# A change to a kernel

A Trainium2 kernel in Tile. Each change is traced through the code before it is run; then its result is given, and at the end why.

## The inputs

From the reference program:

~~~python
kernel_name = 'mk_gnn_resnorm_d1_gnn_r16_466f2a'
~~~

The reference program's inputs, by name, type and shape:

~~~text
x: float32 [3125, 128]
src: int32 [100000]
dst: int32 [100000]
edge_type_5: int32 [100000]
L0_gnn_W_Q: float32 [5, 8, 128, 16]
L0_gnn_W_K: float32 [5, 8, 128, 16]
L0_gnn_W_V: float32 [5, 8, 128, 16]
L0_gnn_attn_bias: float32 [5, 8]
L0_gnn_out_proj_w: float32 [128, 128]
L0_gnn_out_proj_b: float32 [128]
L0_gnn_ln_gamma: float32 [128]
L0_gnn_ln_beta: float32 [128]
~~~

## The kernel

This version passes the check below. Parts that the changes do not touch are left out, as marked.

~~~python
from contextlib import ExitStack
import concourse.bass as bass
import concourse.tile as tile
from concourse import mybir
from concourse._compat import with_exitstack
from concourse.masks import make_identity
F32 = mybir.dt.float32
BF16 = mybir.dt.bfloat16
I32 = mybir.dt.int32
AF = mybir.ActivationFunctionType
ALU = mybir.AluOpType
AX = mybir.AxisListType
PSUM = bass.MemoryType.PSUM
DRAM = bass.MemoryType.DRAM
P = 128
N = 3125
NT = 25
NP = NT * P
R = 5
HEADS = 8
HD = 16
H = 128
E = 100000
C = 782
EP = P * C
NROW = R * NP
QW = H + HEADS
KVW = 2 * H
SW = H + 2 * HEADS
J = 34
NG = C // J
LN_EPS = 1e-5
BIG = 1e30
NEG4 = -4e9
GE = 512
T = GE // P
NGR = -(-E // GE)
HG = 99
HR = NGR - HG
G3 = 3
STEPS = [G3] * ((NGR - 4) // G3) + [2, 2]
NST = len(STEPS)
G0 = [sum(STEPS[:k]) for k in range(NST + 1)]
AT = [(k, i) for k in range(NST) for i in range(STEPS[k])]
WN = 25
WR = WN * R
RH = 3
QN = 8
QR = QN * R
NTILE = -(-E // P)
LANES = R * HEADS
L3 = G3 * LANES
SEG = 64
WIDE = GE + 2 * SEG
MW = WIDE + 1
PADS = GE - SEG - (E - (NGR - 1) * GE) + (2 * HG - NGR) * (GE - SEG)
PW = H + HEADS
FAR = 4000
AHEAD = 3
KVB = 6
KVA = 3
SHUT = -(2.0 ** 126)
# ... lines 63 to 79 left out
):
    nc = tc.nc
    flag = ctx.enter_context(tc.tile_pool(name="flag", bufs=1))
    n_bad_i = flag.tile([1, 1], I32, name="n_bad_i")
# ... lines 84 to 89 left out
    with tc.If(n_bad > 0):
        general_path(
            tc, x, src, dst, edge_type, w_q, w_k, w_v, attn_bias, out_w, out_b, gamma, beta, out
        )
assert G0[-1] == NGR
def slack(b):
    n = min(P * b, N)
    e = E * n / N
    return int(5.0 * max(e * (1 - e / E), 0.0) ** 0.5) + 16 if 0 < n < N else 0
def full_at(b):
    last = P * E // N * (b + 1) + slack(b + 1)
    return -(-min(E, last) // GE) - 1 if b < NT - 1 else NGR - 1
def block_of(g):
    return min(
        b for b in range(NT)
        if b == NT - 1 or P * E // N * (b + 1) - slack(b + 1) >= min(E, (g + 1) * GE)
    )
def windowed_path(
    tc, n_bad_i, x, src, dst, edge_type, w_q, w_k, w_v, attn_bias, out_w, out_b, gamma, beta, out
):
    nc = tc.nc
    ctx = ExitStack()
    const = ctx.enter_context(tc.tile_pool(name="const", bufs=1))
    dram = ctx.enter_context(tc.tile_pool(name="dram", bufs=1, space=DRAM))
    kv_d = dram.tile([((NT - 1) * P + 64) * R, KVW], F32, name="kv_d")
    q_d = dram.tile([NP * R * 3, H], BF16, name="q_d")
    key_d = dram.tile([NGR, GE], BF16, name="key_d")
    msk_d = dram.tile([NGR, MW], BF16, name="msk_d")
    def keep(name, shape, dt=F32):
        return const.tile(shape, dt, name=name)
    idx = keep("idx", [P, T, NGR], I32)
    nkey = keep("nkey", [P, T, NGR])
    over = keep("over", [P, NGR, R])
# ... lines 123 to 132 left out
    def kv_tile(i):
        pool = ctx.enter_context(tc.tile_pool(name=f"kvp{i}", bufs=1))
        return pool.tile([P, T * G3, KVW], F32, name=f"kv{i}")
    early = [kv_tile(i) for i in range(KVA)]
    pre = ExitStack()
    load = pre.enter_context(tc.tile_pool(name="load", bufs=1))
    pps = pre.enter_context(tc.tile_pool(name="pps", bufs=1, space=PSUM))
    work = pre.enter_context(tc.tile_pool(name="work", bufs=2))
# ... lines 141 to 143 left out
    xn = keep("xn", [P, NT, H])
    nc.vector.memset(xn[:, NT - 1, :], 0.0)
    fr = load.tile([1, NGR * T], I32, name="fr")
    nc.vector.memset(fr[:, NTILE:], 0)
    wn = load.tile([2 * R * HEADS, H * HD], F32, name="wn")
    wnq = load.tile([R * HEADS, H * HD], F32, name="wnq")
    def load_x(c0, c1):
        nc.sync.dma_start(
            xn[:, c0:c1, :], x[c0 * P : c1 * P].rearrange("(i p) h -> p i h", p=P)
        )
# ... lines 154 to 168 left out
    def load_rows(name, a, pad):
        t = load.tile([HG, 2, GE], I32, name=name)
        nc.vector.memset(t[:, 1, :], pad)
        nc.sync.dma_start(t[:, 0, :], a[: HG * GE].rearrange("(g i) -> g i", i=GE))
        nc.sync.dma_start(
            t[: HR - 1, 1, :], a[HG * GE : (NGR - 1) * GE].rearrange("(g i) -> g i", i=GE)
        )
        rest = E - (NGR - 1) * GE
        nc.gpsimd.dma_start(
            t[HR - 1 : HR, 1, :rest], a[(NGR - 1) * GE :].rearrange("(g i) -> g i", g=1)
        )
        return t
    mid = SEG + 1
    dst_w = load.tile([HG, 2, mid + GE + SEG], I32, name="dst_w")
    nc.vector.memset(dst_w[:, 1, :], FAR)
    nc.vector.memset(dst_w[:, 0, :mid], -1)
    def rows_of(first, n):
        return bass.AP(
            tensor=dst.tensor, offset=dst.offset + first * GE - mid, ap=[[GE, n], [1, mid + GE + SEG]]
        )
# ... lines 189 to 193 left out
    rest = E - (NGR - 1) * GE
# ... lines 195 to 205 left out
    lr = load.tile([1, NGR], I32, name="lr")
# ... lines 207 to 212 left out
    base = load.tile([HG, 2], I32, name="base")
    def iota(name, pattern, n, base=0, mult=0, dt=F32, pool=const):
        t = pool.tile([P, n], dt, name=name)
        nc.gpsimd.iota(
            t, pattern=pattern, base=base, channel_multiplier=mult,
            allow_small_or_imprecise_dtypes=True,
        )
        return t
# ... lines 221 to 234 left out
    lo = load.tile([1, NGR], F32, name="lo")
    hi = load.tile([1, NGR], F32, name="hi")
# ... lines 237 to 244 left out
    def turn(b):
        tp = pps.tile([P, P], F32, name="tp", tag="tr", bufs=2)
        nc.tensor.transpose(tp, xn[:, b, :], ident)
        xT = work.tile([P, P], F32, name="xT", bufs=6)
        (nc.scalar.copy if b in (1, 3) else nc.vector.tensor_copy)(xT, tp)
        return xT
    xT = {b: turn(b) for b in range(4)}
    wkv = load.tile([P, R, 2, H], F32, name="wkv")
    kv_to = wkv.rearrange("h r s (k d) -> h s r k d", d=HD)
    q_to = wq.rearrange("h r (k d) -> h r k d", d=HD)
    for n, d0 in enumerate(range(0, HD, 4)):
        wp = pps.tile([P, 4, 2, R, HEADS], F32, name="wp", tag="pr", bufs=4)
# ... lines 257 to 265 left out
    def query_weights(d0):
        wp = pps.tile([P, 8, R, HEADS], F32, name="wpq", tag="wp", bufs=2)
        for d in range(8):
            nc.tensor.transpose(
                wp[:, d].rearrange("h r k -> h (r k)"), wnq[:, d0 + d :: HD],
                ident[: R * HEADS, : R * HEADS],
            )
        nc.scalar.copy(q_to[:, :, :, d0 : d0 + 8], wp.rearrange("h d r k -> h r k d"))
    frf = load.tile([1, NGR], F32, name="frf")
    gap = load.tile([P, NGR], F32, name="gap")
    def begins():
        nc.vector.tensor_copy(frf, fr[:, ::T])
        nc.vector.tensor_copy(first, fr[:, ::T])
        nc.vector.tensor_scalar_mul(first15, fr, float(R * 3))
        fp = pps.tile([P, NGR], F32, name="fp", tag="tr", bufs=2)
        nc.tensor.matmul(fp, ones[0:1, :], frf, start=True, stop=True)
        firsts = load.tile([P, NGR], F32, name="firsts")
        nc.vector.tensor_copy(firsts, fp)
        nc.vector.memset(gap[:, 0:1], 0.0)
        nc.vector.tensor_tensor(
            gap[:, 1:], firsts[:, 1:], firsts[:, : NGR - 1], op=ALU.subtract
        )
    def spills():
        nc.vector.scalar_tensor_tensor(
            gap[:, 1:], gap[:, 1:], float(R), nkey[:, T - 1, : NGR - 1],
            op0=ALU.mult, op1=ALU.add,
        )
        nc.vector.tensor_tensor(
            over,
            gap[:, :, None].to_broadcast([P, NGR, R]),
            nrel[:, None, :].to_broadcast([P, NGR, R]),
            op=ALU.is_equal,
        )
    row_in = keep("row_in", [P, 1])
    gather_heads = keep("gather_heads", [P, G3, HEADS])
    def lanes():
        third = load.tile([P, 2], I32, name="third")
# ... lines 303 to 315 left out
    def table(b, xT):
        n_ = P if b < NT - 1 else 64
        kvs = work.tile([P, R * 2, H], F32, name="kvs", bufs=3)
        wf = wkv.rearrange("h r s c -> h (r s) c")
        for n, (c0, c1) in enumerate(((0, 4), (4, 8), (8, 10))):
            pr = pps.tile([P, 4, H], F32, name="pr", tag="pr", bufs=4)
# ... lines 322 to 332 left out
    kvrow = load.tile([HG, 2, GE], F32, name="kvrow")
    keyr = load.tile([HG, 2, GE], F32, name="keyr")
    near = load.tile([HG, 2, T], F32, name="near")
    typr = load.tile([HG, 2, GE], F32, name="typr")
    def keys_a():
        nc.vector.tensor_copy(base, dst_r[:, :, 0])
        basef = load.tile([HG, 2], F32, name="basef")
        nc.vector.tensor_copy(basef, base)
        for s in range(2):
            nc.vector.tensor_scalar(
                keyr[:, s, :], dst_r[:, s, :], basef[:, s : s + 1], float(R),
                op0=ALU.subtract, op1=ALU.mult,
            )
        nc.vector.tensor_copy(near, keyr[:, :, ::P])
    def to_rows(rows, t):
        nc.scalar.dma_start(rows[:HG, :], t[:, 0])
        for p0, p1 in ((0, HR - 1), (HR - 1, HR)):
            nc.scalar.dma_start(rows[HG + p0 : HG + p1, :], t[p0:p1, 1])
    def keys_b():
        nc.vector.tensor_tensor(keyr, keyr, typ_r, op=ALU.add)
        keyb = load.tile([HG, 2, GE], BF16, name="keyb")
        nc.vector.tensor_tensor(
            keyb.rearrange("g s (t i) -> g (s t) i", i=P),
            keyr.rearrange("g s (t i) -> g (s t) i", i=P),
            near.rearrange("g s t -> g (s t)")[:, :, None].to_broadcast([HG, 2 * T, P]),
            op=ALU.subtract,
        )
        to_rows(key_d, keyb)
    def keys_c():
        nc.vector.scalar_tensor_tensor(
            kvrow.rearrange("g s i -> g (s i)"), src_r.rearrange("g s i -> g (s i)"), float(R),
            typ_r.rearrange("g s i -> g (s i)"), op0=ALU.mult, op1=ALU.add,
        )
        nc.scalar.copy(typr, typ_r)
    msk = load.tile([HG, 2, MW], BF16, name="msk")
    def masks_a():
        nc.vector.memset(msk[:, :, WIDE:], -BIG)
        nc.vector.tensor_tensor(
            msk[:, :, :WIDE], dst_w[:, :, :WIDE], dst_w[:, :, 1 : WIDE + 1], op=ALU.not_equal
        )
    def masks_b():
        nc.vector.tensor_scalar_mul(msk[:, :, :WIDE], msk[:, :, :WIDE], -BIG)
        to_rows(msk_d, msk)
    def along(a, s, put):
        ep = pps.tile([P, T, HG], F32, name="ep", tag="wp", bufs=2)
        for t in range(T):
            nc.tensor.transpose(ep[:, t, :], a[:, s, t * P : (t + 1) * P], ident[:HG, :HG])
        n = HR if s else HG
        put(ep[:, :, :n], slice(s * HG, s * HG + n), n)
    def put_idx(ep, g, n):
        nc.vector.tensor_copy(idx[:, :, g], ep)
    def put_key(ep, g, n):
        nc.scalar.mul(nkey[:, :, g], ep, -1.0)
    def turn_types(s):
        ep = pps.tile([P, T, HG], F32, name="ep", tag="wp", bufs=2)
        for t in range(T):
            nc.tensor.transpose(ep[:, t, :], typr[:, s, t * P : (t + 1) * P], ident[:HG, :HG])
        return ep
    def put_typ(ep, s, r):
        done, g0, n = 0, s * HG, HR if s else HG
        while done < n:
            k0 = AT[g0 + done][0]
            i = STEPS[k0]
            m = min(sum(c == i for c in STEPS[k0:]), (n - done) // i)
            nc.vector.tensor_scalar(
                shut[:, k0 : k0 + m, r, : T * i].rearrange("p k (t i) -> p k t i", i=i),
                ep[:, :, done : done + m * i].rearrange("p t (k i) -> p k t i", i=i),
                float(r), SHUT, op0=ALU.not_equal, op1=ALU.mult,
            )
            done += m * i
    def sorted_rows():
        srt = load.tile([HG, 2, GE], BF16, name="srt")
        nc.vector.tensor_tensor(
            srt[:, :, : GE - 1], dst_r[:, :, : GE - 1], dst_r[:, :, 1:], op=ALU.is_gt
        )
        nc.vector.tensor_reduce(vio[:HG, 0:1], srt[:, :, : GE - 1], AX.XY, ALU.add)
    def short_rows():
        lng = load.tile([HG, 2, GE - SEG], BF16, name="lng")
        nc.vector.tensor_tensor(
            lng, dst_r[:, :, : GE - SEG], dst_r[:, :, SEG:], op=ALU.is_equal
        )
        nc.vector.tensor_reduce(vio[:HG, 1:2], lng, AX.XY, ALU.add)
    def sorted_ends():
        lrf = load.tile([1, 2, NGR], F32, name="lrf")
# ... lines 417 to 430 left out
    def short_tiles():
        spans = load.tile([HG, 2, T], F32, name="spans")
# ... lines 433 to 439 left out
        last = load.tile([1, 1], F32, name="last")
# ... lines 441 to 446 left out
    def checks():
        vp = pps.tile([P, 8], F32, name="vp", tag="tr", bufs=2)
        nc.tensor.matmul(vp, ones, vio, start=True, stop=True)
        nc.vector.tensor_reduce(vio[:, 0:1], vp, AX.X, ALU.add)
        nc.vector.tensor_scalar_add(n_bad_i, vio[0:1, 0:1], -float(PADS + 1))
    typ_ep = {}
    def types(s, rs):
        def run():
            if s not in typ_ep:
                typ_ep[s] = turn_types(s)
            for r in rs:
                put_typ(typ_ep[s], s, r)
        return run
# ... lines 460 to 489 left out
    def store_rows(b, q3):
        nc.sync.dma_start(
            q_d[b * P * R * 3 : (b + 1) * P * R * 3, :].rearrange("(p c) h -> p (c h)", c=3 * R),
            q3.rearrange("p r s h -> p (r s h)"),
        )
    first_q = 4
    tps, xts, prs = [], [], []
    for b in range(first_q):
        tp = pps.tile([P, P], F32, name="tp", tag="tr", bufs=2)
        nc.tensor.transpose(tp, xn[:, b, :], ident)
        xt = work.tile([P, P], F32, name="xT", bufs=6)
        nc.scalar.copy(xt, tp)
        q3 = work.tile([P, R, 3, H], BF16, name="q3", bufs=3)
        for c0, c1 in ((0, RH), (RH, R)):
            n_ = c1 - c0
            pr = pps.tile([P, 4, H], F32, name="pr", tag="pr", bufs=4)
            nc.tensor.matmul(pr[:, :n_], xt, wq[:, c0:c1, :], start=True, stop=True)
            nc.scalar.copy(q3[:, c0:c1, 0, :], pr[:, :n_])
            rem = work.tile([P, RH, H], F32, name="rem", bufs=2)
# ... lines 509 to 523 left out
    ow = load.tile([P, H], F32, name="ow")
# ... lines 525 to 532 left out
    op_ = pps.tile([P, P], F32, name="op_", tag="tr", bufs=2)
# ... lines 534 to 536 left out
    ps = ctx.enter_context(tc.tile_pool(name="ps", bufs=1, space=PSUM))
    kvs_ = early + [kv_tile(i) for i in range(KVA, KVB)]
    flow = ctx.enter_context(tc.tile_pool(name="flow", bufs=2))
    live = {}
    def groups(k):
        return range(G0[k], G0[k + 1]) if 0 <= k < NST else ()
    def starts(table, a, b, engine):
        _, at = nc.values_load_multi_w_load_instructions(
            table[0:1, a:b],
            engines=[engine],
            min_val=0,
            max_val=(N - 1) * (R * 3 if table is first15 else 1),
            skip_runtime_bounds_check_because="destinations are nodes",
        )
        return at
    SPE, ACTE = mybir.EngineType.SP, mybir.EngineType.Activation
    def gather(k):
        kv, n = kvs_[k % KVB], len(groups(k))
        for i, g in enumerate(groups(k)):
            for t in range(-(-min(GE, E - g * GE) // P)):
                nc.gpsimd.indirect_dma_start(
                    out=kv[:, t * n + i, :], out_offset=None, in_=kv_d[:, :],
                    in_offset=bass.IndirectOffsetOnAxis(ap=idx[:, t, g : g + 1], axis=0),
                )
    def turn_q(b):
        tp = ps.tile([P, P], F32, name="tp", tag="fin")
        nc.tensor.transpose(tp, xn[:, b, :], ident)
        live["tp", b] = tp
    def turned(b):
        live["xT", b] = xT = flow.tile([P, P], F32, name="xTq", bufs=1)
        nc.scalar.copy(xT, live.pop(("tp", b)))
    def queries(b, c0, c1):
        if c0 == 0:
            live["q3", b] = flow.tile([P, R, 3, H], BF16, name="q3", bufs=1)
        pr = ps.tile([P, c1 - c0, H], F32, name="prq", tag="fin")
        nc.tensor.matmul(pr, live["xT", b], wq[:, c0:c1, :], start=True, stop=True)
        live["pr", b, c0] = pr, live["q3", b][:, c0:c1], c1 - c0
    def first_part(b, c0):
        pr, q3, n = live["pr", b, c0]
        nc.scalar.copy(q3[:, :, 0, :], pr)
    def remainder(b, c0):
        pr, q3, n = live.pop(("pr", b, c0))
        nc.vector.tensor_tensor(pr, pr, q3[:, :, 0, :], op=ALU.subtract)
        live["rem", b, c0] = pr, q3
    def second_part(b, c0):
        rem, q3 = live["rem", b, c0]
        nc.scalar.copy(q3[:, :, 1, :], rem)
    def third_part(b, c0):
        rem, q3 = live.pop(("rem", b, c0))
        nc.vector.tensor_tensor(q3[:, :, 2, :], rem, q3[:, :, 1, :], op=ALU.subtract)
    def store_q(b):
        live.pop(("xT", b))
        store_rows(b, live.pop(("q3", b)))
    def fetch(k):
        gs = groups(k)
        n = len(gs)
        kt = flow.tile([3 * QR, G3, GE], BF16, name="kt", bufs=2)
# ... lines 594 to 597 left out
        qw = flow.tile([3 * QR, T * G3, H], BF16, name="qw", bufs=3)
# ... lines 599 to 602 left out
    def fetch_masks(k):
        n = len(groups(k))
        live["mk", k] = mk = flow.tile([L3, MW], BF16, name="mk", bufs=3)
        rows = msk_d[G0[k] : G0[k] + n]
        nc.sync.dma_start(
            mk[: n * LANES, :],
            bass.AP(tensor=rows.tensor, offset=rows.offset, ap=[[MW, n], [0, LANES], [1, MW]]),
        )
    def spot(k):
        n = len(groups(k))
        hot = flow.tile([3 * QR, G3, GE], BF16, name="hot", bufs=2)
        nc.vector.tensor_scalar(
            hot[:, :n], live.pop(("kt", k))[:, :n], row_in[: 3 * QR], None, op0=ALU.is_equal
        )
        live["hot", k] = hot
    def spread_q(k):
        hot, qw, n = live.pop(("hot", k)), live.pop(("qw", k)), len(groups(k))
        live["qe", k] = qe = ps.tile([P, T * G3, H], F32, name="qe")
        for i in range(n):
            for t in range(T):
                nc.tensor.matmul(
                    qe[:, t * n + i, :], hot[:, i, t * P : (t + 1) * P], qw[:, t * n + i, :],
                    start=True, stop=True,
                )
    def heads(a):
        return a.rearrange("p g (k d) -> p g k d", d=HD)
    def products(k):
        n = T * len(groups(k))
        kv, qe = kvs_[k % KVB], live.pop(("qe", k))
        live["prod", k] = prod = flow.tile([P, T * G3, H], F32, name="prod", bufs=1)
        nc.vector.tensor_tensor(prod[:, :n], kv[:, :n, :H], qe[:, :n], op=ALU.mult)
    def lanes_of(k):
        if ("lx", k) not in live:
            live["lx", k] = flow.tile([P, T * (G3 + 1), R, HEADS], F32, name="lx", bufs=3)
        return live["lx", k]
    def near(a, k, p, i):
        q = slice(p, p + SEG)
        nc.vector.tensor_tensor(
            a,
            live["lg", k][q, i : i + 1, :].to_broadcast([SEG, R, HEADS]),
            shut[q, k, :, i : i + 1].to_broadcast([SEG, R, HEADS]),
            op=ALU.add,
        )
    def logits(k):
        n = len(groups(k))
        lg = ps.tile([P, T * G3 * HEADS], F32, name="lg", tag="small")
        lg = live["lg", k] = lg[:, : T * n * HEADS].rearrange("p (t k) -> p t k", k=HEADS)
        nc.vector.tensor_reduce(lg, heads(live.pop(("prod", k))[:, : T * n]), AX.X, ALU.add)
        if k:
            near(lanes_of(k - 1)[:SEG, len(groups(k - 1)) + 1], k, 0, 0)
        else:
            nc.vector.memset(lanes_of(0)[P - SEG :, (T - 1) * (G3 + 1)], 0.0)
        lx = lanes_of(k)
        nc.vector.tensor_tensor(
            lx.rearrange("p (t j) r k -> p t j r k", t=T)[:, :, 1 : n + 1],
            lg[:, :, None, :].to_broadcast([P, T * n, R, HEADS]).rearrange(
                "p (t i) r k -> p t i r k", t=T
            ),
            shut[:, k, :, : T * n].rearrange("p r n -> p n r")[:, :, :, None].to_broadcast(
                [P, T * n, R, HEADS]
            ).rearrange("p (t i) r k -> p t i r k", t=T),
            op=ALU.add,
        )
        del live["lg", k]
    def pass_on(k):
        n = len(groups(k))
        if k + 1 < NST:
            nc.scalar.copy(
                lanes_of(k + 1)[P - SEG :, (T - 1) * (G3 + 1)],
                live["lx", k][P - SEG :, (T - 1) * (G3 + 1) + n],
            )
        else:
            nc.vector.memset(live["lx", k][:SEG, n + 1], 0.0)
    def turned_lanes(k, c, p, w, j):
        n = len(groups(k))
        nc.tensor.transpose(
            live["lt", k][: n * LANES, c : c + w],
            live["lx", k][p : p + w, j : j + n].rearrange("p g r k -> p (g r k)"),
            ident[p : p + w, p : p + w],
        )
    def turn_logits(k):
        live["lt", k] = ps.tile([L3, 4 * GE // 2], F32, name="lt")
        for t in range(T):
            turned_lanes(k, 2 * SEG + t * P, 0, P, t * (G3 + 1) + 1)
        turned_lanes(k, SEG, P - SEG, SEG, (T - 1) * (G3 + 1))
    def turn_next(k):
        turned_lanes(k, 2 * SEG + GE, 0, SEG, 2)
        del live["lx", k]
    def keep_logits(k):
        n = len(groups(k)) * LANES
        ls = flow.tile([L3, GE], F32, name="ls", bufs=3)
        nc.scalar.copy(ls[:n], live["lt", k][:n, 2 * SEG : 2 * SEG + GE])
        live["ls", k] = ls
    def scans(k):
        n = len(groups(k)) * LANES
        mk, lt = live.pop(("mk", k)), live["lt", k][:n, SEG : SEG + WIDE]
        nc.vector.tensor_tensor_scan(
            lt, mk[:n, :WIDE], lt, -BIG, op0=ALU.add, op1=ALU.max
        )
        nc.vector.tensor_tensor_scan(
            lt[:, ::-1], mk[:n, WIDE:0:-1], lt[:, ::-1], -BIG, op0=ALU.add, op1=ALU.max
        )
    def less_max(k):
        n = len(groups(k)) * LANES
        lt, ls = live.pop(("lt", k)), live["ls", k]
        nc.vector.scalar_tensor_tensor(
            ls[:n], lt[:n, 2 * SEG : 2 * SEG + GE], floor[:n], ls[:n],
            op0=ALU.max, op1=ALU.subtract,
        )
    def exps(k):
        n = len(groups(k)) * LANES
        ls = live["ls", k]
        nc.scalar.activation(ls[:n], ls[:n], AF.Exp, scale=-0.25)
    def turn_exps(k):
        n = len(groups(k))
        ls = live.pop(("ls", k))
        ex = ps.tile([P, T * G3, HEADS], F32, name="ex", tag="small")[:, : T * n]
        for t in range(T):
            nc.tensor.matmul(
                ex[:, t * n : (t + 1) * n], ls[: n * LANES, t * P : (t + 1) * P],
                gather_heads[: n * LANES, :n], start=True, stop=True,
            )
        live["ex", k] = ex
    def weights(k):
        n = T * len(groups(k))
        wv = flow.tile([P, T * G3, PW], F32, name="wv")
        nc.scalar.copy(wv[:, :n, H:], live["ex", k])
        live["wv", k] = wv
    def weigh(k):
        n = T * len(groups(k))
        wv, kv, ex = live["wv", k], kvs_[k % KVB], live.pop(("ex", k))
        nc.vector.tensor_tensor(
            heads(wv[:, :n, :H]), heads(kv[:, :n, H:]),
            ex[:, :, :, None].to_broadcast([P, n, HEADS, HD]), op=ALU.mult,
        )
    def places(g):
        at = flow.tile([P, T, WR], F32, name="at", bufs=5)
        for t in range(T):
            nc.scalar.activation(
                at[:, t, :], row_at[:, :WR], AF.Abs, bias=nkey[:, t, g : g + 1], scale=1.0
            )
        nc.scalar.activation(at, at, AF.Relu, bias=1.0, scale=-1.0)
        live["at", g] = at
    def sums(g):
        k, i = AT[g]
        n = len(groups(k))
        if i == 0:
            live["both", k] = ps.tile([P, G3 * (PW + HEADS)], F32, name="both")
        pp = total(k)[:, i]
        at, wv = live.pop(("at", g)), live["wv", k]
        for t in range(T):
            if g and t == T - 1:
                last, j = AT[g - 1]
                nc.tensor.matmul(
                    pp[:R], over[:, g, :], live["wv", last][:, t * len(groups(last)) + j, :],
                    start=False, stop=False,
                )
            nc.tensor.matmul(
                pp[:WR], at[:, t, :], wv[:, t * n + i, :], start=(t == 0), stop=(t == T - 1)
            )
        if i == 0:
            live.pop(("wv", k - 1), None)
    def total(k):
        return live["both", k][:, : G3 * PW].rearrange("p (g c) -> p g c", g=G3)
    def norm(k):
        n, pp = len(groups(k)), total(k)
        tot = live["both", k][:, G3 * PW :].rearrange("p (g c) -> p g c", g=G3)[:WR, :n]
        nc.vector.tensor_scalar_add(tot, pp[:WR, :n, H:PW], 1e-12)
        den = flow.tile([WR, G3, HEADS], F32, name="den", bufs=1)[:, :n]
        nc.vector.reciprocal(den, tot)
        o5 = flow.tile([WR, G3, H], F32, name="o5")
        nc.vector.tensor_tensor(
            o5[:, :n].rearrange("p g (k d) -> p g k d", d=HD),
            pp[:WR, :n, :H].rearrange("p g (k d) -> p g k d", d=HD),
            den[:, :, :, None].to_broadcast([WR, n, HEADS, HD]),
            op=ALU.mult,
        )
        live["o5", k] = o5
        live.pop(("both", k))
    def relations(k):
        o5 = live.pop(("o5", k))
        live["nodes", k] = nodes = ps.tile([P, G3, WN], F32, name="nodes", tag="fin")
        for i, g in enumerate(groups(k)):
            nc.tensor.matmul(nodes[:, i], o5[:, i], rsum[:WR], start=True, stop=True)
    def by_node(k):
        for i, f in enumerate(starts(first, G0[k], G0[k + 1], ACTE)):
            nc.scalar.copy(oT[:, bass.ds(f, WN)], live["nodes", k][:, i])
    def project(b):
        n = min(P, N - b * P)
        pj = ps.tile([P, H], F32, name="pj", tag="fin")
        nc.tensor.matmul(pj[:n], oT[:, b * P : b * P + n], out_wT, start=True, stop=False)
        nc.tensor.matmul(pj[:n], ones[0:1, :n], lift, start=False, stop=True)
        live["pj", b] = pj
    def pair():
        return flow.tile([P, 2, nc.vector.BN_AGGR_DIM], F32, name="mv", bufs=4)
    def moments(mv, h, n):
        stats = flow.tile([P, nc.vector.BN_STATS_DIM], F32, name="stats")
        nc.vector.bn_stats(stats[:n], h)
        nc.vector.bn_aggr(mv[:n], stats[:n])
    def residual(b):
        n = min(P, N - b * P)
        if ("mv", b) not in live:
            live["mv", b] = pair()
            nc.vector.memset(live["mv", b], 0.0)
        xb = xn[:, b, :]
        nc.vector.tensor_tensor(xb[:n], xb[:n], beta_t[:n], op=ALU.add)
        h = flow.tile([P, H], F32, name="h", bufs=3)
        nc.vector.tensor_tensor(h[:n], live.pop(("pj", b))[:n], xb[:n], op=ALU.add)
        moments(live["mv", b][:, 0, :], h[:n], n)
        live["h", b] = h
    def roots(b):
        sd = flow.tile([P, 2], F32, name="sd")
        nc.scalar.activation(sd, live["mv", b][:, :, 1], AF.Sqrt, bias=eps_t, scale=1.0)
        live["sd", b] = sd
    def norms(b):
        sd, mv = live.pop(("sd", b)), live.pop(("mv", b))
        nc.vector.reciprocal(sd, sd)
        if b < NT:
            n = min(P, N - b * P)
            h = live.pop(("h", b))
            nc.vector.scalar_tensor_tensor(
                h[:n], h[:n], mv[:n, 0, 0:1], gamma_t[:n], op0=ALU.subtract, op1=ALU.mult
            )
            y = flow.tile([P, H], F32, name="y")
            nc.vector.scalar_tensor_tensor(
                y[:n], h[:n], sd[:n, 0:1], xn[:n, b, :], op0=ALU.mult, op1=ALU.add
            )
            if ("mv", b + 1) not in live:
                live["mv", b + 1] = pair()
                nc.vector.memset(live["mv", b + 1], 0.0)
            nxt = live["mv", b + 1]
            moments(nxt[:, 1, :], y[:n], n)
            live["y", b] = y
        if b:
            n = min(P, N - (b - 1) * P)
            z = flow.tile([P, H], F32, name="z")
            nc.vector.tensor_scalar(
                z[:n], live.pop(("y", b - 1))[:n], mv[:n, 1, 0:1], sd[:n, 1:2],
                op0=ALU.subtract, op1=ALU.mult,
            )
            live["z", b - 1] = z
    def store_z(b):
        n = min(P, N - b * P)
        nc.sync.dma_start(out[b * P : b * P + n, :], live.pop(("z", b))[:n, :])
    done_at = {b: min(AT[full_at(b)][0] + 3, NST + 1) for b in range(NT)}
    for b in range(1, NT):
        done_at[b] = max(done_at[b], done_at[b - 1] + 1)
    done_at[NT] = done_at[NT - 1] + 1
    block_at = {k: b for b, k in done_at.items()}
# ... lines 852 to 867 left out
    spot(1)
    def take(k):
        if k + 3 < NST:
            fetch(k + 3)
        if k + 1 < NST:
            fetch_masks(k + 1)
        if block_at.get(k - 2):
            store_z(block_at[k - 2] - 1)
    def finish(k):
        if groups(k):
            norm(k)
            relations(k)
            by_node(k)
    def shares(k):
        scans(k)
        less_max(k)
        exps(k)
    def exped(k):
        turn_exps(k)
        weights(k)
    def lanes_turned(k):
        turn_logits(k)
        keep_logits(k)
    for k in range(NST - 1):
        new, old = k >= 1, bool(groups(k - 2))
        q0 = q_at.get(k)
        q, c0, c1 = (
            (q_at[k - 1], 0, RH) if k - 1 in q_at
            else (q_at[k - 2], RH, R) if k - 2 in q_at else (None, 0, 0)
        )
        done, rooted = block_at.get(k), block_at.get(k - 1)
        sum_g, place_g = list(groups(k - 2)), list(groups(k - 2))[1:]
        def place_next():
            if place_g:
                places(place_g.pop(0))
        def sum_next():
            if sum_g:
                sums(sum_g.pop(0))
# ... lines 906 to 942 left out
        sum_next()
        if done is not None:
            project(done)
        if new:
            shares(k - 1)
        take(k)
        if c0:
            store_q(q)
        if groups(k - 1):
            places(G0[k - 1])
        sum_next()
        if rooted is not None:
            norms(rooted)
        if done is not None:
            residual(done)
            roots(done)
    k = NST - 1
    done, rooted = block_at.get(k), block_at.get(k - 1)
    exped(k - 2)
    lanes_turned(k - 1)
    places(G0[k - 2] + 1)
    products(k)
    finish(k - 3)
    weigh(k - 2)
    logits(k)
    pass_on(k)
    for g in groups(k - 2)[2:]:
        places(g)
    turn_next(k - 1)
    sums(G0[k - 2])
    shares(k - 1)
    take(k)
    lanes_turned(k)
    turn_next(k)
    for g in groups(k - 2)[1:]:
        sums(g)
    shares(k)
    if rooted is not None:
        norms(rooted)
    if done is not None:
        project(done)
        residual(done)
        roots(done)
    k = NST
    done, rooted = block_at.get(k), block_at.get(k - 1)
    take(k)
    for j in (k - 2, k - 1):
        exped(j)
        weigh(j)
        for g in groups(j):
            places(g)
        finish(j - 1)
        for g in groups(j):
            sums(g)
    if done is not None:
        project(done)
        residual(done)
    if rooted is not None:
        norms(rooted)
    finish(k - 1)
    if done is not None:
        roots(done)
    ahead = [b for b in range(NT) if done_at[b] > NST]
    for b in ahead:
        project(b)
        residual(b)
    for k in range(NST + 1, done_at[NT] + 3):
        done, rooted = block_at.get(k), block_at.get(k - 1)
        if rooted is not None:
            norms(rooted)
        if done is not None:
            roots(done)
        if block_at.get(k - 2):
            store_z(block_at[k - 2] - 1)
# ... lines 1017 to 1034 left out
):
    nc = tc.nc
    const = ctx.enter_context(tc.tile_pool(name="const", bufs=1))
    dram = ctx.enter_context(tc.tile_pool(name="dram", bufs=1, space=DRAM))
    ps = ctx.enter_context(tc.tile_pool(name="ps", bufs=1, space=PSUM))
    q_tab = dram.tile([NROW + 1, QW], F32, name="q_tab")
    kv_tab = dram.tile([NROW + 1, KVW], F32, name="kv_tab")
    presorted = dram.tile([EP, 2], I32, name="presorted")
    by_pair = dram.tile([EP, 2], I32, name="by_pair")
    states = dram.tile([EP + 1, SW], F32, name="states")
    edges = ctx.enter_context(tc.tile_pool(name="edges", bufs=1))
    pay = edges.tile([P, C, 2], I32, name="pay")
    pos = edges.tile([P, C], F32, name="pos")
    pos_i = edges.tile([P, C], I32, name="pos_i")
    ones_c = edges.tile([P, C], F32, name="ones_c")
    nc.vector.memset(ones_c, 1.0)
    load_ctx = ExitStack()
    load = load_ctx.enter_context(tc.tile_pool(name="load", bufs=1))
    def load_edges(name, a, pad):
        t = load.tile([P, C], I32, name=name)
        nc.vector.memset(t, pad)
        for p0, p1 in ((0, 112), (112, 127)):
            rows = a[p0 * C : p1 * C]
            nc.sync.dma_start(t[p0:p1, :], rows.rearrange("(p c) -> p c", c=C))
        rest = E - 127 * C
        nc.sync.dma_start(t[127:128, :rest], a[127 * C : E].rearrange("(p c) -> p c", p=1))
        return t
# ... lines 1062 to 1064 left out
    x_t = const.tile([P, NT, H], F32, name="x_t")
# ... lines 1066 to 1069 left out
    ident = const.tile([P, P], F32, name="ident")
    make_identity(nc, ident)
    step_i = const.tile([P, P], I32, name="step_i")
    nc.gpsimd.iota(step_i, pattern=[[1, P]], base=0, channel_multiplier=-1)
    lane = const.tile([P, P], BF16, name="lane")
# ... lines 1075 to 1077 left out
    row0 = const.tile([P, 1], F32, name="row0")
# ... lines 1079 to 1085 left out
    before = const.tile([P, P], F32, name="before")
    nc.vector.tensor_scalar(before, step_i, 0.0, None, op0=ALU.is_gt)
    upto = const.tile([P, P], F32, name="upto")
    nc.vector.tensor_scalar(upto, step_i, 0.0, None, op0=ALU.is_ge)
    ones = const.tile([P, P], F32, name="ones")
    nc.vector.memset(ones, 1.0)
    zeros = const.tile([1, KVW], F32, name="zeros")
# ... lines 1093 to 1102 left out
    def scatter(table, group):
        for j in range(C):
            st = nc.gpsimd.indirect_dma_start(
                out=table[:, :],
                out_offset=bass.IndirectOffsetOnAxis(ap=pos_i[:, j : j + 1], axis=0),
                in_=pay[:, j, :],
                in_offset=None,
            )
            tc.declare_no_dep(st.ins, group=group, reason="every edge has a row of its own")
            tc.add_to_no_dep_group(group, st.ins)
    digit = load.tile([P, C], I32, name="digit")
    here = load.tile([P, C], F32, name="here")
    run = load.tile([P, C], F32, name="run")
    off = load.tile([P, 1], F32, name="off")
    so_far = load.tile([P, 1], F32, name="so_far")
    value = load.tile([P, 1], F32, name="value")
    def rank_by_digit(n_values):
# ... lines 1120 to 1122 left out
        with tc.For_i(0, n_values, 1):
            nc.vector.tensor_scalar(here, digit, value, None, op0=ALU.is_equal)
            nc.vector.tensor_tensor_scan(run, ones_c, here, 0.0, op0=ALU.mult, op1=ALU.add)
            both = ps.tile([P, 2], F32, name="small", tag="small", bufs=2)
# ... lines 1127 to 1142 left out
    gamma_t = const.tile([P, H], F32, name="gamma_t")
    nc.sync.dma_start(gamma_t, gamma.partition_broadcast(P))
    beta_t = const.tile([P, H], F32, name="beta_t")
    nc.sync.dma_start(beta_t, beta.partition_broadcast(P))
    out_b_t = const.tile([P, H], F32, name="out_b_t")
    nc.sync.dma_start(out_b_t, out_b.partition_broadcast(P))
    eps_t = const.tile([P, 1], F32, name="eps_t")
    nc.vector.memset(eps_t, LN_EPS)
    def transposed(in_, name):
        t = ps.tile([P, P], F32, name=name, tag="tr", bufs=2)
        nc.tensor.transpose(t, in_, ident)
        return t
    out_wT = const.tile([P, H], F32, name="out_wT")
    with tc.tile_pool(name="proj", bufs=2) as proj:
        w = proj.tile([P, 3 * R, H], F32, name="w", bufs=1)
# ... lines 1158 to 1163 left out
        bias4 = proj.tile([P, R, HEADS], F32, name="bias4", bufs=1)
        nc.scalar.dma_start(bias4, attn_bias.partition_broadcast(P))
        nc.vector.tensor_scalar_mul(bias4, bias4, 4.0)
        ow = proj.tile([P, H], F32, name="ow", bufs=1)
# ... lines 1168 to 1171 left out
        for i in range(NT):
            xT = proj.tile([P, P], F32, name="xT")
            nc.vector.tensor_copy(xT, transposed(x_t[:, i, :], "xT_ps"))
            qs = proj.tile([P, R, QW], F32, name="qs")
            kvs = proj.tile([P, R, 2, H], F32, name="kvs")
            kvf = kvs.rearrange("p r s h -> p (r s) h")
            for n, (b0, b1) in enumerate(((0, 4), (4, 7), (7, 11), (11, 15))):
                pr = ps.tile([P, 4, H], F32, name="pr", bufs=3)
# ... lines 1180 to 1192 left out
    last_i = const.tile([P, P], I32, name="last_i")
    with tc.tile_pool(name="hist", bufs=2) as hist:
        digit_i = hist.tile([P, 2, C], I32, name="digit_i", bufs=1)
        nc.vector.tensor_scalar(digit_i[:, 0, :], pay[:, :, 1], P - 1, None, op0=ALU.bitwise_and)
        nc.vector.tensor_scalar(digit_i[:, 1, :], pay[:, :, 1], 7, None, op0=ALU.arith_shift_right)
        digits = hist.tile([P, 2, C], BF16, name="digits", bufs=1)
        nc.vector.tensor_copy(digits, digit_i)
        table = ps.tile([P, P], F32, name="table", tag="acc")
        for g in range(NG):
            hot = hist.tile([P, 2, J, P], BF16, name="hot")
# ... lines 1203 to 1217 left out
        n_edges = hist.tile([P, P], F32, name="n_edges", bufs=1)
        nc.vector.tensor_copy(n_edges, table)
        ends = ps.tile([P, 2, P], F32, name="ends", tag="acc")
        nc.tensor.matmul(ends[:, 0, :], upto, n_edges, start=True, stop=True)
        nc.tensor.matmul(ends[:, 1, :], ones, n_edges, start=True, stop=True)
        first = hist.tile([P, P + 1], F32, name="first", bufs=1)
# ... lines 1224 to 1228 left out
        last = hist.tile([P, P], F32, name="last", bufs=1)
        nc.vector.tensor_tensor(last, first[:, :P], ends[:, 0, :], op=ALU.add)
        nc.vector.scalar_tensor_tensor(last, n_edges, 0.0, last, op0=ALU.is_gt, op1=ALU.mult)
        nc.vector.tensor_scalar_add(last_i, last, float(EP))
    idx = edges.tile([P, C, 2], I32, name="idx")
    nc.sync.dma_start(idx, by_pair.rearrange("(p c) w -> p c w", c=C))
    reset = edges.tile([P, C], F32, name="reset")
# ... lines 1236 to 1238 left out
    trail = const.tile([P, SW], F32, name="trail")
    state_rows = states[:EP].rearrange("(p c) w -> p c w", c=C)
    with tc.tile_pool(name="flow", bufs=2) as flow:
        old = None
        for g in range(NG):
            j0 = g * J
            q = flow.tile([P, J, QW], F32, name="q")
            kv = flow.tile([P, J, KVW], F32, name="kv")
# ... lines 1247 to 1256 left out
            st = flow.tile([P, J, SW], F32, name="st")
# ... lines 1258 to 1261 left out
            lg = flow.tile([P, J, HEADS], F32, name="lg")
# ... lines 1263 to 1276 left out
            ex = flow.tile([P, 2, J, HEADS], F32, name="ex")
# ... lines 1278 to 1314 left out
    with tc.tile_pool(name="carry", bufs=1) as carry:
        key0 = carry.tile([P, 1], F32, name="key0")
        nc.vector.tensor_copy(key0, idx[:, 0, 1:2])
        key1 = carry.tile([P, 1], F32, name="key1")
        nc.vector.tensor_copy(key1, idx[:, C - 1, 1:2])
        same = carry.tile([P, P], F32, name="same")
# ... lines 1321 to 1328 left out
        shut = carry.tile([P, P], F32, name="shut")
# ... lines 1330 to 1333 left out
        wide = carry.tile([P, HEADS, P], F32, name="wide")
# ... lines 1335 to 1337 left out
        cm = carry.tile([P, HEADS], F32, name="cm")
        nc.vector.tensor_reduce(cm, wide, AX.X, ALU.max)
        part = carry.tile([P, HEADS, P], F32, name="part")
# ... lines 1341 to 1345 left out
        nc.scalar.activation(part, part, AF.Exp, scale=-0.25)
# ... lines 1347 to 1349 left out
        came = ps.tile([P, H + HEADS], F32, name="came", tag="acc")
# ... lines 1351 to 1355 left out
        lead = carry.tile([P, C], F32, name="lead")
        nc.vector.tensor_scalar(lead, idx[:, :, 1], key0, None, op0=ALU.is_equal)
        end = carry.tile([P, 1], F32, name="end")
        nc.vector.tensor_reduce(end, lead, AX.X, ALU.add)
        end_i = carry.tile([P, 1], I32, name="end_i")
        nc.vector.tensor_tensor(end_i, end, row0, op=ALU.add)
        got = carry.tile([P, SW], F32, name="got")
# ... lines 1363 to 1368 left out
        new = carry.tile([P, SW], F32, name="new")
        nm = new[:, H + HEADS :]
        nc.vector.tensor_tensor(nm, got[:, H + HEADS :], cm, op=ALU.max)
        f = carry.tile([P, 2, HEADS], F32, name="f")
        nc.vector.tensor_tensor(f[:, 0, :], got[:, H + HEADS :], nm, op=ALU.subtract)
        nc.vector.tensor_tensor(f[:, 1, :], cm, nm, op=ALU.subtract)
        nc.scalar.activation(f, f, AF.Exp, scale=0.25)
        add = carry.tile([P, H + HEADS], F32, name="add")
# ... lines 1377 to 1393 left out
    with tc.tile_pool(name="node", bufs=3) as node:
        def normed(y, h):
            stats = node.tile([P, nc.vector.BN_STATS_DIM], F32, name="stats")
            nc.vector.bn_stats(stats, h)
            mv = node.tile([P, nc.vector.BN_AGGR_DIM], F32, name="mv")
            nc.vector.bn_aggr(mv, stats)
            sd = node.tile([P, 1], F32, name="sd")
            nc.scalar.activation(sd, mv[:, 1:2], AF.Sqrt, bias=eps_t, scale=1.0)
            nc.vector.reciprocal(sd, sd)
            nc.vector.tensor_scalar(y, h, mv[:, 0:1], sd, op0=ALU.subtract, op1=ALU.mult)
        for i in range(NT):
            sg = node.tile([P, R, SW], F32, name="sg")
# ... lines 1406 to 1413 left out
            den = node.tile([P, R, HEADS], F32, name="den")
            nc.vector.tensor_scalar_add(den, sg[:, :, H : H + HEADS], 1e-12)
            nc.vector.reciprocal(den, den)
            o5 = node.tile([P, R, HEADS, HD], F32, name="o5")
# ... lines 1418 to 1424 left out
            o = node.tile([P, H], F32, name="o")
            nc.vector.tensor_reduce(o, o5.rearrange("p r k d -> p (k d) r"), AX.X, ALU.add)
            oT = node.tile([P, P], F32, name="oT")
            nc.scalar.copy(oT, transposed(o, "o_ps"))
            pj = ps.tile([P, H], F32, name="pj", tag="pr", bufs=3)
            nc.tensor.matmul(pj, oT, out_wT, start=True, stop=True)
            h = node.tile([P, H], F32, name="h")
            nc.vector.tensor_tensor(h, pj, out_b_t, op=ALU.add)
            nc.vector.tensor_tensor(h, h, x_t[:, i, :], op=ALU.add)
            y = node.tile([P, H], F32, name="y")
# ... lines 1435 to 1438 left out
            z = node.tile([P, H], F32, name="z")
# ... lines 1440 to 1442 left out
_INS = [
# ... lines 1444 to 1456 left out
def kernel(**inputs):
# ... lines 1458 to 1462 left out
    for name in _INS:
        a = np.ascontiguousarray(inputs[name])
        arrays[f"in_{name}"] = a
        args.append(
            nc.dram_tensor(f"in_{name}", a.shape, mybir.dt.from_np(a.dtype), kind="ExternalInput").ap()
        )
    args.append(nc.dram_tensor("out_0", (N, H), F32, kind="ExternalOutput").ap())
# ... lines 1470 to 1474 left out
~~~

## The check

Each version is built for the chip and then run in the instruction-level simulator with its race detector on. The run must end, and the outputs must be finite and agree with the reference within bounds. A version can fail by a data race, a semaphore race, a deadlock, NaN or inf, wrong values, a read of memory that it has not written, or a refusal by the build. The simulator fills memory that was never written with NaN and refuses most reads of bytes that still belong to an earlier tile. Tile gives a tile its slot at its first write; tiles of one tag take their slots in the order in which the code first writes them, while other ready work may be reordered; a deadlock over slots is found when the kernel is built.

## Change 1, to the kernel above

~~~diff
--- before.py
+++ after.py
@@ -99,6 +99,8 @@
 def full_at(b):
     last = P * E // N * (b + 1) + slack(b + 1)
     return -(-min(E, last) // GE) - 1 if b < NT - 1 else NGR - 1
+def tiles_of(g):
+    return -(-min(GE, E - g * GE) // P)
 def block_of(g):
     return min(
         b for b in range(NT)
@@ -553,7 +555,7 @@
     def gather(k):
         kv, n = kvs_[k % KVB], len(groups(k))
         for i, g in enumerate(groups(k)):
-            for t in range(-(-min(GE, E - g * GE) // P)):
+            for t in range(tiles_of(g)):
                 nc.gpsimd.indirect_dma_start(
                     out=kv[:, t * n + i, :], out_offset=None, in_=kv_d[:, :],
                     in_offset=bass.IndirectOffsetOnAxis(ap=idx[:, t, g : g + 1], axis=0),
@@ -680,8 +682,8 @@
             live["lx", k][p : p + w, j : j + n].rearrange("p g r k -> p (g r k)"),
             ident[p : p + w, p : p + w],
         )
-    def turn_logits(k):
-        live["lt", k] = ps.tile([L3, 4 * GE // 2], F32, name="lt")
+    def turn_logits(k, room=None):
+        live["lt", k] = ps.tile([L3, 4 * GE // 2], F32, name="lt") if room is None else room
         for t in range(T):
             turned_lanes(k, 2 * SEG + t * P, 0, P, t * (G3 + 1) + 1)
         turned_lanes(k, SEG, P - SEG, SEG, (T - 1) * (G3 + 1))
@@ -723,9 +725,10 @@
                 gather_heads[: n * LANES, :n], start=True, stop=True,
             )
         live["ex", k] = ex
-    def weights(k):
+    def weights(k, wv=None):
         n = T * len(groups(k))
-        wv = flow.tile([P, T * G3, PW], F32, name="wv")
+        if wv is None:
+            wv = flow.tile([P, T * G3, PW], F32, name="wv")
         nc.scalar.copy(wv[:, :n, H:], live["ex", k])
         live["wv", k] = wv
     def weigh(k):
@@ -737,28 +740,31 @@
         )
     def places(g):
         at = flow.tile([P, T, WR], F32, name="at", bufs=5)
-        for t in range(T):
+        n = tiles_of(g)
+        for t in range(n):
             nc.scalar.activation(
                 at[:, t, :], row_at[:, :WR], AF.Abs, bias=nkey[:, t, g : g + 1], scale=1.0
             )
-        nc.scalar.activation(at, at, AF.Relu, bias=1.0, scale=-1.0)
+        nc.scalar.activation(at[:, :n], at[:, :n], AF.Relu, bias=1.0, scale=-1.0)
         live["at", g] = at
     def sums(g):
         k, i = AT[g]
         n = len(groups(k))
-        if i == 0:
+        if i == 0 and ("both", k) not in live:
             live["both", k] = ps.tile([P, G3 * (PW + HEADS)], F32, name="both")
         pp = total(k)[:, i]
         at, wv = live.pop(("at", g)), live["wv", k]
-        for t in range(T):
-            if g and t == T - 1:
+        end = tiles_of(g) - 1
+        for t in range(end + 1):
+            if g and t == end:
                 last, j = AT[g - 1]
                 nc.tensor.matmul(
-                    pp[:R], over[:, g, :], live["wv", last][:, t * len(groups(last)) + j, :],
+                    pp[:R], over[:, g, :],
+                    live["wv", last][:, (T - 1) * len(groups(last)) + j, :],
                     start=False, stop=False,
                 )
             nc.tensor.matmul(
-                pp[:WR], at[:, t, :], wv[:, t * n + i, :], start=(t == 0), stop=(t == T - 1)
+                pp[:WR], at[:, t, :], wv[:, t * n + i, :], start=(t == 0), stop=(t == end)
             )
         if i == 0:
             live.pop(("wv", k - 1), None)
@@ -787,9 +793,9 @@
     def by_node(k):
         for i, f in enumerate(starts(first, G0[k], G0[k + 1], ACTE)):
             nc.scalar.copy(oT[:, bass.ds(f, WN)], live["nodes", k][:, i])
-    def project(b):
+    def project(b, tag="fin"):
         n = min(P, N - b * P)
-        pj = ps.tile([P, H], F32, name="pj", tag="fin")
+        pj = ps.tile([P, H], F32, name="pj", tag=tag)
         nc.tensor.matmul(pj[:n], oT[:, b * P : b * P + n], out_wT, start=True, stop=False)
         nc.tensor.matmul(pj[:n], ones[0:1, :n], lift, start=False, stop=True)
         live["pj", b] = pj
@@ -799,13 +805,16 @@
         stats = flow.tile([P, nc.vector.BN_STATS_DIM], F32, name="stats")
         nc.vector.bn_stats(stats[:n], h)
         nc.vector.bn_aggr(mv[:n], stats[:n])
-    def residual(b):
+    def shifted(b):
         n = min(P, N - b * P)
         if ("mv", b) not in live:
             live["mv", b] = pair()
             nc.vector.memset(live["mv", b], 0.0)
         xb = xn[:, b, :]
         nc.vector.tensor_tensor(xb[:n], xb[:n], beta_t[:n], op=ALU.add)
+    def residual(b):
+        n = min(P, N - b * P)
+        xb = xn[:, b, :]
         h = flow.tile([P, H], F32, name="h", bufs=3)
         nc.vector.tensor_tensor(h[:n], live.pop(("pj", b))[:n], xb[:n], op=ALU.add)
         moments(live["mv", b][:, 0, :], h[:n], n)
@@ -882,9 +891,9 @@
         scans(k)
         less_max(k)
         exps(k)
-    def exped(k):
+    def exped(k, wv=None):
         turn_exps(k)
-        weights(k)
+        weights(k, wv)
     def lanes_turned(k):
         turn_logits(k)
         keep_logits(k)
@@ -954,66 +963,79 @@
         if rooted is not None:
             norms(rooted)
         if done is not None:
+            shifted(done)
             residual(done)
             roots(done)
     k = NST - 1
-    done, rooted = block_at.get(k), block_at.get(k - 1)
-    exped(k - 2)
+    o = k - 2
+    rest = [b for b in range(NT) if done_at[b] >= k]
+    begun = rest[0] - 1
+    assert done_at[begun] == k - 1 and rest == [NT - 2, NT - 1]
+    assert full_at(rest[0]) < G0[k] and len(groups(k)) == 2
+    exped(o)
     lanes_turned(k - 1)
-    places(G0[k - 2] + 1)
+    places(G0[o] + 1)
     products(k)
-    finish(k - 3)
-    weigh(k - 2)
     logits(k)
+    weigh(o)
+    turn_next(k - 1)
     pass_on(k)
-    for g in groups(k - 2)[2:]:
-        places(g)
-    turn_next(k - 1)
-    sums(G0[k - 2])
-    shares(k - 1)
-    take(k)
-    lanes_turned(k)
+    room = ps.tile([P, T * G3, H], F32, name="qe").rearrange("p n h -> p (n h)")
+    turn_logits(k, room[:L3, : 2 * GE])
     turn_next(k)
-    for g in groups(k - 2)[1:]:
-        sums(g)
-    shares(k)
-    if rooted is not None:
-        norms(rooted)
-    if done is not None:
-        project(done)
-        residual(done)
-        roots(done)
-    k = NST
-    done, rooted = block_at.get(k), block_at.get(k - 1)
-    take(k)
-    for j in (k - 2, k - 1):
-        exped(j)
-        weigh(j)
-        for g in groups(j):
-            places(g)
-        finish(j - 1)
-        for g in groups(j):
-            sums(g)
-    if done is not None:
-        project(done)
-        residual(done)
-    if rooted is not None:
-        norms(rooted)
-    finish(k - 1)
-    if done is not None:
-        roots(done)
-    ahead = [b for b in range(NT) if done_at[b] > NST]
-    for b in ahead:
-        project(b)
-        residual(b)
-    for k in range(NST + 1, done_at[NT] + 3):
-        done, rooted = block_at.get(k), block_at.get(k - 1)
-        if rooted is not None:
-            norms(rooted)
-        if done is not None:
-            roots(done)
-        if block_at.get(k - 2):
-            store_z(block_at[k - 2] - 1)
+    scans(k - 1)
+    norm(o - 1)
+    relations(o - 1)
+    by_node(o - 1)
+    sums(G0[o])
+    keep_logits(k)
+    places(G0[o] + 2)
+    less_max(k - 1)
+    exps(k - 1)
+    scans(k)
+    less_max(k)
+    exps(k)
+    sums(G0[o] + 1)
+    places(G0[k - 1])
+    exped(k - 1)
+    weigh(k - 1)
+    sums(G0[o] + 2)
+    places(G0[k - 1] + 1)
+    exped(k, kvs_[(k - 3) % KVB][:, :, :PW])
+    weigh(k)
+    live["both", k - 1] = room[:, 2 * GE : 2 * GE + G3 * (PW + HEADS)]
+    sums(G0[k - 1])
+    places(G0[k])
+    norm(o)
+    relations(o)
+    by_node(o)
+    sums(G0[k - 1] + 1)
+    places(G0[k] + 1)
+    norms(begun)
+    for b in rest:
+        shifted(b)
+    norm(k - 1)
+    sums(G0[k])
+    relations(k - 1)
+    by_node(k - 1)
+    sums(G0[k] + 1)
+    project(rest[0], "small")
+    store_z(begun - 1)
+    norm(k)
+    relations(k)
+    by_node(k)
+    residual(rest[0])
+    roots(rest[0])
+    project(rest[1])
+    norms(rest[0])
+    store_z(rest[0] - 1)
+    residual(rest[1])
+    roots(rest[1])
+    norms(rest[1])
+    store_z(rest[0])
+    roots(NT)
+    norms(NT)
+    store_z(rest[1])
     ctx.close()
 @with_exitstack
 def general_path(
~~~

### Trace

1. Hunks in order.
 - `tiles_of(g)`: the edge tile count of a group; `gather` uses it unchanged in value.
 - `turn_logits(k, room)`: `lt` may live in a supplied PSUM area.
 - `weights(k, wv)` and `exped(k, wv)`: `wv` may live in a supplied SBUF area.
 - `places`, `sums`: loop over `tiles_of(g)` tiles; `both` may be pre-seeded.
 - `project(b, tag)`: PSUM tag may be "small".
 - `residual` is split into `shifted` and `residual`; the main loop calls both.
 - The tail from `k = NST - 1` on is rewritten. It touches, among others, tags qe, lt, small, fin, both, wv, at, mv, z, and `kvs_[2]`.

2. Numbers. NGR = 196, because 195·512 = 99840 leaves 160 edges. STEPS is 64 threes then 2, 2, so NST = 66. At the tail k = 65 and o = 63. Groups are 189–191 for 63, 192–193 for 64 and 194–195 for 65. `tiles_of` gives 4 everywhere except group 195, where it gives 2.

3. Do the new asserts hold?
 - `full_at(22)`: 94208 + 385 = 94593, giving 184; step 61, so done_at 64.
 - `full_at(21)` is 176, giving 61, so it does not push block 22.
 - `full_at(23)`: 98304 + 220 = 98524, giving 192; step 64, so min(67, 67) = 67.
 - Block 24 gives max(67, 68) = 68, and entry 25 is 69.
 - So `rest` = [23, 24], `begun` = 22 with done_at 64 = k − 1, 192 < 194, and two groups. All hold.

4. `sums` for 195: t = 0 with start, then at t = 1 the `over` product, then the main product with stop. The spill reads tile `(T - 1) * 2 + 0` = 6 of `wv`, the last tile of group 194, as before. `places(195)` writes `at[:, :2]`, and only tiles 0 and 1 are read, so nothing unwritten is consumed. `weigh(65)` still reads kv rows 5 and 7, which no gather of this step fills. Slot 65 % 6 = 5 was filled for all 12 rows at k = 59, so the bytes are finite and their products are no longer summed.

5. PSUM space: fin 1, qe 3 (12·128·4 = 6144 B), small 1, lt 2 (4096 B), both 1 (432·4 = 1728 B), in all 8 banks. `room` carries `name="qe"`, the name of the earlier tiles, so it takes their slot. A 512 B `pj` fits the bank of "small".

6. `room` as `lt` for 65: columns 0–1023 are banks 0 and 1. The transposes write 64–128, 128–640 in four pieces ending at 256, 384, 512 and 640, and 640–704. None crosses column 512, and `scans` reads 64–704 on 80 partitions, all written. `both` for 64 is columns 1024–1455, wholly in bank 2 and below 1536. The Trainium skill's page on PSUM says a first matmul clears written-bits only in its own bank, so `sums(192)` does not disturb `lt`. Within that bank the groups run one after another on TensorE, and matmuls complete in program order. Can `room` get its slot? `products(k)`, the last reader of qe(65), is written ahead of it.

7. Tag "small", one buffer. `exped(o)` puts ex(63) there. `logits(k)` now writes lg(65) there before the code reaches `weigh(o)`, which still reads ex(63). Is that a slot cycle? The first write of lg must wait for the release of ex(63), hence for `weigh(o)`. `weigh(o)` needs ex(63), the kv of slot 63 % 6 = 3, and wv(63), already created by `weights(o)`. None of these comes from `logits(k)`. First writes of one tag keep code order; `weigh(o)` writes an existing tile and is ready work, so it may be placed ahead of the blocked reduction on VectorE. The inverted text loses overlap but forms no cycle of data. It leans on that reordering, and so remains the doubtful spot.

8. The rest of "small": lg(65) is last read inside `logits(k)`. ex(64) follows and ends at `weigh(k - 1)`; ex(65) ends at `weigh(k)`; then pj(23) comes, read by `residual(rest[0])`. Each ends before the next begins.

9. Tag "both": `norm(o - 1)` precedes `sums(G0[o])`, which opens both(63). both(64) is in `room`. both(65) opens at `sums(G0[k])`, after `norm(o)`. Tag "fin": nodes 62, 63, 64 and 65 are each copied by `by_node` before the next `relations`, then pj(24). Tag "lt": lt(63) was consumed by the last loop trip's `shares(63)`, and lt(64) is the last tile.

10. Logit edges: `logits(65)` calls `near` into lx(64), then `turn_next(k - 1)` reads it. `pass_on(65)` zeroes column n + 1 = 3 on 64 partitions. `turn_next(65)` reads columns 2–3 afterwards; column 2 is group 195's first tile. `scans(k - 1)` follows `turn_next(k - 1)`, and mk(65) came from `take(64)`.

11. `wv` has two buffers. wv(63) follows wv(62). wv(64) takes the slot of wv(62), whose last reader is `sums(189)`, written before `exped(k - 1)`. wv(65) sits in `kvs_[62 % 6]` = `kvs_[2]`, `[:, :, :136]` of 256 columns. Its step 62 values were last read in `weigh(62)` during trip 64, and no step 68 gathers into it. Tile tracks that write-after-read. `sums(194)` needs wv(64), still live, and wv(65); rows 0–7 are fully written by `weights` and `weigh`.

12. `at`, five buffers: at most two or three are live at once, and each `places(g)` precedes `sums(g)`. Group 189 was placed at trip 64 by `places(G0[k - 1])`.

13. Node order: `by_node` runs for 62, 63, 64, 65 in sequence, so later windows overwrite earlier ones as before. `project(23)` comes after `by_node(64)`, and block 23 ends by group 192. Group 194 starts at edge 99328, above 98524, so `by_node(65)` does not own columns of that block. `project(24)` comes after all.

14. Normalisation: `norms(22)` makes mv(23) and z(21). `shifted` adds beta to 23 and 24 once each and makes mv(24). `residual(23)` and `roots(23)` follow, then `norms(23)` fills the second half of mv(24) before `roots(24)`. `norms(24)` makes mv(25) for `roots(NT)`. mv stays within its four buffers. Stores go 21, 22, 23, 24; the loop's `take(63)` stored 20, and `take(65)` would have stored nothing, since block_at has no 63. Every row is stored once.

15. Operands: the changed VectorE work takes one PSUM tensor at most, ScalarE handles the PSUM copies, and GpSimd gets nothing new. The hidden middle of the loop body is unprinted; its values rest on unchanged calls.

16. Weighing: no step found a wrong value, unwritten read or bank clash. The riskiest new access is lg(65) taking the single "small" buffer ahead of `weigh(o)` in the text. It is closed because the `weigh(o)` inputs `live["wv", k], kvs_[k % KVB], live.pop(("ex", k))` owe nothing to `logits(k)`. The forecast is a pass, with a slot deadlock as the leading alternative.

Verdict before the run: it passes the check (chance of passing: 77 in 100).

### Result

The version deadlocked.

~~~text
DeadlockException: Deadlock detected!
Tile lg_13184 (needed by I-13185, InstTensorReduce from kernel.py::652) is waiting for a slot of tag 'small' of pool 'ps' (bufs=1); all of that tag's slots are held by ex_13161.
If the tiles on a line above must be live at the same time, raise bufs= for their tag or give some of them another tag.
  line 1492, in kernel: with tile.TileContext(nc) as tc:
~~~

## Trying a fix

The message says that lg_13184, needed by the InstTensorReduce I-13185, waits for a slot of tag 'small' (bufs=1) held by ex_13161. In the rewritten tail `exped(o)` makes ex(63) in that slot. Then `logits(k)` makes lg(65) and reduces into it, and only afterwards does `weigh(o)` make the last read of ex(63). The change set the two lines in the order `logits(k)`, `weigh(o)`; the old tail had weigh(k - 2) first. Step 7 saw the inversion but trusted reordering to place the read ahead, which the build did not do. A repair can write the last read of ex(63) before the first write of lg(65). Swapping the two lines does so without another PSUM bank, of which all eight are taken. The other uses of "small", and those of fin, both, lt, qe and wv in the tail, already end before their successor's first write in the text.

~~~diff
--- before.py
+++ after.py
@@ -977,6 +977,6 @@
     places(G0[o] + 1)
     products(k)
+    weigh(o)
     logits(k)
-    weigh(o)
     turn_next(k - 1)
     pass_on(k)
~~~

With `weigh(o)` first, ex(63) has no reader left when lg(65) asks for the single slot, and `weigh(o)` needs only kv slot 3, wv(63) and ex(63), all produced earlier. No tile or byte is added. What remains is a fault that the deadlock hid: the shared `room` area, wv(65) in `kvs_[2]`, or the shortened tiles of group 195. A recount of their slots and readers finds none, so a pass is likely. Chance of passing: 88 in 100.

The patched version passed the check.

The run confirms that this order clears the deadlock for the check, and it reports no further fault; the patched version was not run on a chip. The swap cures the fault and keeps the rest of the new tail. It gives up only the place of `logits(k)` ahead of `weigh(o)`. Another place would be the tag: lg(65) could go under "fin", free there as far as the printed lines show, but no run tested it.

## Why change 1 failed

The deciding rule: where each engine issues in the written order, as inside `tc.manual_schedule()`, in which `windowed_path` runs, and a tag has one buffer, a new tile's first write must not stand ahead of the old tile's last reader on the same engine. The slot counts and the message bear it out. That the ordering stage did not lift `weigh(o)` past the blocked reduction is inferred from the failure and the repair; the exact scheduler step is not shown.

On a chip. The build stops while the instructions are being ordered, so no program exists and nothing reaches a chip.

On a chip. The build stops while the instructions are being ordered, so no program exists and nothing reaches a chip.

The trace in hindsight. Step 7 found the exact pair, then dismissed it: "it may be placed ahead of the blocked reduction on VectorE". It trusted a reordering of ready work that `tc.manual_schedule()`, in which `windowed_path` runs, does not allow, and took the absence of a data cycle for the absence of a slot cycle. The warning was printed: `bufs=1` on pool `ps`, `tag="small"` on both tiles, and a removed tail with the safe order.

In the other single-buffer PSUM tags of the new tail, the previous tile's last reader is written first: `by_node` before the next `relations`, `products(k)` before `room`, `norm(o)` before the last `both`. Against those, the inversion under "small" stood out and should have been the forecast. Step 16 repeated the false closure. The group counts of step 2, the `done_at` values of step 3 and the bank sum of step 5 hold, and the patched version keeps them.

To carry over. When a change reorders helpers that share a one-buffer tag, check that the old tile's last reader is written before the new tile's first write. Inside `tc.manual_schedule()`, do not count on Tile to lift a later reader on the same engine past the blocked write.
